# A change to a kernel

A Trainium2 kernel in raw Bass. Each change is traced through the code before it is run; then its result is given, and at the end why.

## The inputs

From the reference program:

~~~python
kernel_name = 'mk_seq_postln_d2_jaxref_r8_551b4a'
~~~

The reference program's inputs, by name, type and shape:

~~~text
L0_attn_x: float32 [4, 1024, 128]
L0_attn_W_dq: float32 [64, 128]
L0_attn_W_uq: float32 [128, 64]
L0_attn_W_dkv: float32 [64, 128]
L0_attn_W_uk: float32 [128, 64]
L0_attn_W_uv: float32 [128, 64]
L0_attn_W_o: float32 [128, 128]
L0_ffn_Wqkv: float32 [6, 128, 3072]
L0_ffn_q_scale: float32 [6, 64]
L0_ffn_k_scale: float32 [6, 64]
L0_ffn_Wo: float32 [6, 1024, 128]
L0_ffn_ln_g: float32 [6, 128]
L0_ffn_ln_b: float32 [6, 128]
L0_ffn_W1: float32 [6, 128, 682]
L0_ffn_b1: float32 [6, 682]
L0_ffn_W2: float32 [6, 341, 128]
L0_ffn_b2: float32 [6, 128]
L1_attn_dw_w: float32 [128, 1, 4]
L1_attn_dw_b: float32 [128]
L1_attn_pw_w: float32 [128, 128]
L1_attn_pw_b: float32 [128]
L1_attn_conv_gamma: float32 [128]
L1_attn_gru_gamma: float32 [128]
L1_attn_ff_gamma: float32 [128]
L1_attn_w_hg: float32 [4, 32, 96]
L1_attn_w_out: float32 [4, 48, 32]
L1_attn_w_gate: float32 [128, 341]
L1_attn_w_value: float32 [128, 341]
L1_attn_w_ff_out: float32 [341, 128]
L1_ffn_wqkv: float32 [2, 128, 1536]
L1_ffn_q_scale: float32 [2, 64]
L1_ffn_k_scale: float32 [2, 64]
L1_ffn_wo: float32 [2, 512, 128]
L1_ffn_ln_g: float32 [2, 128]
L1_ffn_ln_b: float32 [2, 128]
L1_ffn_w1: float32 [2, 128, 682]
L1_ffn_b1: float32 [2, 682]
L1_ffn_w2: float32 [2, 341, 128]
L1_ffn_b2: float32 [2, 128]
~~~

## The kernel

This version passes the check below. Parts that the changes do not touch are left out, as marked.

~~~python
from contextlib import ExitStack
import numpy as np
import concourse.bass as bass
from concourse import mybir
F32 = mybir.dt.float32
BF16 = mybir.dt.bfloat16
ALU = mybir.AluOpType
ACT = mybir.ActivationFunctionType
AX_X = mybir.AxisListType.X
ds = bass.ds
P = 128
SEQS, SEQ = 4, 1024
TOK = SEQS * SEQ
TILES = SEQ // P
HALF = 512
X0 = P
PAD = 3 * P
HD = 64
GH = 8
GW = GH * HD
SCRATCH = 10 * 1024
ARENA = 27 * 1024
LEAD = 4
MASKED = -1e30
OFF = -3e38
HID = int(P * 4 * 2 / 3)
HC = [114, 114, 113]
HO = [0, 114, 228]
NORM_EPS = 1e-5
MLA_HEADS, MLA_HD, MLA_LAT = 16, 8, 64
DI = 48
CONV = 4
LOCAL = {"L0": dict(layers=6, groups=2, window=32), "L1": dict(layers=2, groups=1, window=64)}
AHEAD = 3
ROPE_TILES = TILES + AHEAD
def after(n):
    return n + 1 + LEAD
class Machine:
# ... lines 39 to 42 left out
        sb = self.sb
        self.xa = sb("xa", [P, X0 + TOK + PAD])
        self.xb = sb("xb", [P, X0 + TOK])
        self.xres = sb("xres", [P, X0 + TOK])
        self.hn = sb("hn", [P, TOK + HALF])
        self.ident = sb("ident", [P, P])
# ... lines 49 to 52 left out
        self.ident_bf = sb("ident_bf", [P, P], BF16)
        self.arena = sb("arena", [P, ARENA])
        self.psum = ctx.enter_context(nc.psum_tensor("psum", [P, 8, HALF], F32))
    def sb(self, name, shape, dt=F32):
        return self.ctx.enter_context(self.nc.sbuf_tensor(name, shape, dt))
# ... lines 58 to 65 left out
    def sem(self, name):
        s = self.ctx.enter_context(self.nc.semaphore(name))
        self.sems.append(s)
        return s
    def settle(self, eng):
        eng.sem_inc(self.settled, 1)
    def phase_end(self):
        nums = sorted(s.num for s in self.sems)
        self.nc.all_engine_barrier(sems_to_clear=range(nums[0], nums[-1] + 1))
# ... lines 75 to 77 left out
        self.sq, at = m.carve(0, [P, 2, HALF])
        self.lnv, at = m.carve(at, [P, 2, HALF])
        self.y0, at = m.carve(at, [P, 2, HALF])
        self.t1, at = m.carve(at, [P, 2, HALF])
        self.t2, at = m.carve(at, [P, 2, HALF])
        self.t3, at = m.carve(at, [P, 2, HALF])
        self.un, at = m.carve(at, [P, 2, HALF])
        self.fl, at = m.carve(at, [P, 2, HALF])
# ... lines 86 to 96 left out
    def phase(self, kind, terms=None, src=None, gain=None, bias=None, out=None, out_at=0, out2=None, sp_work=None):
        nc, m, s = self.m.nc, self.m, self
        layer = kind == "layer"
# ... lines 100 to 108 left out
        def chunk(buf, n, at=X0):
# ... lines 110 to 201 left out
                def _(pool):
                    for n in range(CH):
                        pool.wait_ge(s.s_out, after(n))
                        nc.gpsimd.tensor_copy(chunk(out2, n, out_at), chunk(out, n, out_at))
        m.phase_end()
class Ffn:
    def __init__(self, m):
        self.m = m
        self.w1 = m.sb("ffn_w1", [P, 2 * HID])
        self.w2 = m.sb("ffn_w2", [HC[0], 3, P])
        self.vec = m.sb("ffn_vec", [P, 9])
        self.gate, at = m.carve(0, [HC[0], 3, HALF])
        self.u, at = m.carve(at, [HC[0], 3, HALF])
# ... lines 215 to 221 left out
    def load(self, sp, w1, w2, vec):
        sp.dma_start(self.w1[:, :], w1).then_inc(self.s_load, 16)
        sp.dma_start(self.w2[:, 0:2, :], w2[0:HO[2], :].rearrange("(c p) n -> p c n", c=2)).then_inc(self.s_load, 16)
        sp.dma_start(self.w2[0:HC[2], 2, :], w2[HO[2]:HID, :]).then_inc(self.s_load, 16)
        sp.dma_start(self.vec[:, :], vec).then_inc(self.s_load, 16)
        sp.wait_ge(self.s_load, 64)
    def phase(self, src, dst, func, sp_work=None, pool_work=None):
# ... lines 229 to 232 left out
        with nc.Block() as block:
# ... lines 234 to 260 left out
            def _(act):
                act.preload_act_table(func)
                act.sem_inc(s.s_gate, LEAD)
                with act.Fori(0, CH) as n:
                    for c in range(3):
                        act.wait_ge(s.s_gp, after(3 * n + c))
                        act.wait_ge(s.s_u, after(3 * (n - 1) + c))
                        nc.scalar.activation(s.gate[0:HC[c], c, :], gates[0:HC[c], c, :], func,
                                             bias=s.vec[0:HC[c], 6 + c:7 + c]).then_inc(s.s_gate, 1)
            @block.vector
            def _(dve):
                dve.sem_inc(s.s_u, LEAD)
                dve.sem_inc(s.s_x, LEAD)
                with dve.Fori(0, CH) as n:
                    for c in range(3):
# ... lines 276 to 278 left out
                        nc.vector.scalar_tensor_tensor(s.u[0:HC[c], c, :], avals[0:HC[c], c, :], s.vec[0:HC[c], 3 + c:4 + c],
                                                       s.gate[0:HC[c], c, :], ALU.add, ALU.mult).then_inc(s.s_u, 1)
                    dve.wait_ge(s.s_down, after(n))
                    here = ds(X0 + n * HALF, HALF)
                    nc.vector.scalar_tensor_tensor(dst[:, here], down, s.vec[:, 2:3], src[:, here],
                                                   ALU.add, ALU.add).then_inc(s.s_x, 1)
        m.phase_end()
class Windowed:
    U = 4
    def __init__(self, m):
        self.m = m
        sb, sem, U = m.sb, m.sem, self.U
        self.wqkv, top = m.carve(SCRATCH, [P, 2 * 3 * GW])
        self.wo, top = m.carve(top, [P, 8, P])
# ... lines 293 to 298 stand in the diff
        self.h, at = m.carve(0, [P, U, P])
        self.sq, at = m.carve(at, [P, 2 * GW])
        self.ssq = sb("att_ssq", [P, 2 * GH])
        self.lnv = sb("att_lnv", [P, 2 * GH])
        self.y0 = sb("att_y0", [P, 2 * GH])
        self.t1 = sb("att_t1", [P, 2 * GH])
        self.t2 = sb("att_t2", [P, 2 * GH])
        self.t3 = sb("att_t3", [P, 2 * GH])
        self.rinv = sb("att_rinv", [P, 2 * GH])
        self.qkn, at = m.carve(at, [P, 2, GW])
        self.qcos, at = m.carve(at, [P, GW])
        self.qsin, at = m.carve(at, [P, GW])
        self.kcos, at = m.carve(at, [P, GW])
        self.ksin, at = m.carve(at, [P, GW])
        self.qr, at = m.carve(at, [P, GW])
        self.kr, at = m.carve(at, [P, GW])
        self.qt, at = m.carve(at, [P, 4, P])
        self.kt, top = m.carve(top, [P, U, 4, 2, P])
        self.v, top = m.carve(top, [P, U, GH, HD])
        self.vc, top = m.carve(top, [P, 2, GH, HD])
        self.mx = sb("att_mx", [P, GH])
        self.e, at = m.carve(at, [P, 2, GH, P])
        self.et, at = m.carve(at, [P, GH, P])
        self.den = sb("att_den", [P, GH])
        self.rden = sb("att_rden", [P, GH])
        self.ot, at = m.carve(at, [P, 4, P])
        assert at <= SCRATCH
        self.s_tile_staged = sem("att_tile_staged")
        self.s_q_k_projected = sem("att_q_k_projected")
        self.s_v_projected = sem("att_v_projected")
        self.s_squared = sem("att_squared")
        self.s_squares_summed = sem("att_squares_summed")
        self.s_sums_clamped = sem("att_sums_clamped")
        self.s_sums_ln = sem("att_sums_ln")
        self.s_norm_guess = sem("att_norm_guess")
        self.s_newton1 = sem("att_newton1")
        self.s_newton2 = sem("att_newton2")
# ... lines 336 to 345 left out
        self.s_q_copied = sem("att_q_copied")
        self.s_k_copied = sem("att_k_copied")
        self.s_v_copied = sem("att_v_copied")
        self.s_scores = sem("att_scores")
        self.s_maxima = sem("att_maxima")
        self.s_less_maxima = sem("att_less_maxima")
        self.s_exp = sem("att_exp")
        self.s_weights_transposed = sem("att_weights_transposed")
        self.s_weights_copied = sem("att_weights_copied")
        self.s_values_weighted = sem("att_values_weighted")
        self.s_weights_summed = sem("att_weights_summed")
        self.s_reciprocals = sem("att_reciprocals")
        self.s_weights_divided = sem("att_weights_divided")
        self.s_output_copied = sem("att_output_copied")
        self.s_output_projected = sem("att_output_projected")
        self.s_output_added = sem("att_output_added")
        self.s_loaded = sem("att_loaded")
        self.s_tables_loaded = sem("att_tables_loaded")
    def load(self, sp, wqkv, wo, scale_qk):
        for dst, src in [(self.wqkv[:, 0:wqkv.shape[-1]], wqkv), (self.wo[:, 0:wo.shape[1], :], wo), (self.scale_qk[:, :, :], scale_qk)]:
            sp.dma_start(dst, src).then_inc(self.s_loaded, 16)
        sp.wait_ge(self.s_loaded, 16 * 3)
    def scale_tables(self, pool, loading=False):
        H2 = HD // 2
        if loading:
            pool.wait_ge(self.s_loaded, 16 * 3)
        for i, (side, swap) in enumerate([(0, False), (0, True), (1, False), (1, True)]):
# ... lines 373 to 377 left out
    def phase(self, G, W, sp_work=None):
        nc, m, s, U = self.m.nc, self.m, self, self.U
        NT = U // G
        BODIES = TILES // NT
        UNITS = SEQS * BODIES * U
        ps = m.psum
        p_qk, p_v = ps[:, 0:2, :], ps[:, 2, :]
        p_qt, p_kt = ps[:, 3, :], ps[:, 4, :]
        p_s = ps[:, 3:5, :]
        p_et = ps[:, 6:8, :]
        p_ot, p_wo = ps[:, 5, :], ps[:, 5, 0:P]
        H2 = HD // 2
# ... lines 390 to 393 left out
        def flat(ap):
            return ap.rearrange("p h t -> p (h t)")
        def split(k):
            return k // G, k % G
        def tile_of(j, k):
            return ds(j * NT + split(k)[0], 1)
# ... lines 400 to 408 left out
        def pe_v(pe, n, k):
            tile, g = split(k)
            pe.wait_ge(s.s_v_copied, after(n - 1))
            at = (2 * G + g) * GW
            nc.tensor.matmul(p_v, s.h[:, tile % NT, :], s.wqkv[:, at:at + GW], start=True, stop=True, skip_group_check=True).then_inc(s.s_v_projected, 1)
# ... lines 414 to 438 left out
        def pe_transpose_weights(pe, n, k):
            pe.wait_ge(s.s_weights_divided, after(n))
            for b in range(2):
                pe.wait_ge(s.s_weights_copied, after(2 * (n - 1) + b))
                for c in range(4):
                    mm = nc.tensor.transpose(p_et[:, b, c * P:(c + 1) * P], s.e[:, k % 2, 4 * b + c, :], m.ident[:, :])
                mm.then_inc(s.s_weights_transposed, 1)
# ... lines 446 to 455 left out
        def pe_project_out(pe, n, k):
            pe.wait_ge(s.s_output_copied, after(n))
            for c in range(4):
                mm = nc.tensor.matmul(p_wo, s.wo[:, 4 * split(k)[1] + c, :], s.ot[:, c, :], start=c == 0, stop=True, skip_group_check=True)
            mm.then_inc(s.s_output_projected, 1)
# ... lines 461 to 470 left out
        def act_squares(act, n):
            act.wait_ge(s.s_q_k_projected, after(n))
            act.wait_ge(s.s_squares_summed, after(n - 1))
            nc.scalar.activation(s.sq[:, :].rearrange("p (a c) -> p a c", a=2), p_qk, ACT.Square).then_inc(s.s_squared, 1)
        def act_guess(act, n):
            act.wait_ge(s.s_sums_clamped, after(n))
            nc.scalar.activation(s.lnv[:, :], s.ssq[:, :], ACT.Ln, scale=2.0 ** 16).then_inc(s.s_sums_ln, 1)
            act.wait_ge(s.s_sums_ln, after(n))
            act.wait_ge(s.s_norm_inverse, after(n - 1))
            nc.scalar.activation(s.y0[:, :], s.lnv[:, :], ACT.Exp, scale=-0.5, bias=8 * float(np.log(2.0))).then_inc(s.s_norm_guess, 1)
        def act_qk(act, n, k):
            act.wait_ge(s.s_q_k_transposed, after(n))
            act.wait_ge(s.s_scores, after(n - 1))
            nc.scalar.activation(flat(s.qt[:, :, :]), p_qt, ACT.Copy).then_inc(s.s_q_copied, 1)
            src = p_kt.rearrange("p (c t) -> p c t", c=4)
            nc.scalar.activation(s.kt[0:HD, k % U, :, 0, :], src[0:HD], ACT.Copy)
            nc.scalar.activation(s.kt[HD:P, k % U, :, 1, :], src[HD:P], ACT.Copy).then_inc(s.s_k_copied, 1)
        def act_v(act, n, k):
            act.wait_ge(s.s_v_projected, after(n))
            act.wait_ge(s.s_values_weighted, after(n - 2))
            act.wait_ge(s.s_v_copied, after(n - 1))
            nc.scalar.activation(s.vc[P - W:P, k % 2, :, :], s.v[P - W:P, (k - G) % U, :, :], ACT.Copy)
            nc.scalar.activation(s.vc[0:P - W, k % 2, :, :], heads(p_v)[0:P - W], ACT.Copy)
            nc.scalar.activation(s.v[:, k % U, :, :], heads(p_v), ACT.Copy).then_inc(s.s_v_copied, 1)
        def act_exp(act, n, k):
            act.wait_ge(s.s_less_maxima, after(n))
            nc.scalar.activation(s.e[:, k % 2, :, :], s.e[:, k % 2, :, :], ACT.Exp).then_inc(s.s_exp, 1)
        def act_weights(act, n):
            act.wait_ge(s.s_values_weighted, after(n - 1))
            for b in range(2):
                act.wait_ge(s.s_weights_transposed, after(2 * n + b))
                nc.scalar.activation(flat(s.et[:, 4 * b:4 * b + 4, :]), p_et[:, b, :], ACT.Copy).then_inc(s.s_weights_copied, 1)
        def act_out(act, n):
            act.wait_ge(s.s_values_weighted, after(n))
            act.wait_ge(s.s_output_projected, after(n - 1))
            nc.scalar.activation(flat(s.ot[:, :, :]), p_ot, ACT.Copy).then_inc(s.s_output_copied, 1)
        def dve_sums(dve, n):
            dve.wait_ge(s.s_squared, after(n))
            dve.wait_ge(s.s_newton1, after(n - 1))
            nc.vector.reduce_sum(s.ssq[:, :], heads(s.sq[:, :]), AX_X).then_inc(s.s_squares_summed, 1)
# ... lines 511 to 578 left out
        def pool_divide(pool, n, k):
            pool.wait_ge(s.s_reciprocals, after(n))
            nc.gpsimd.tensor_tensor(s.e[:, k % 2, :, :], s.e[:, k % 2, :, :], s.rden[:, :].unsqueeze(2).to_broadcast([P, GH, P]),
                                    ALU.mult).then_inc(s.s_weights_divided, 1)
        with nc.Block() as block:
# ... lines 584 to 642 left out
            def _(dve):
# ... lines 644 to 656 left out
                with dve.Fori(0, SEQS) as seq:
                    with dve.Fori(0, BODIES) as j:
                        for k in range(U):
                            bi = seq * BODIES + j
# ... lines 661 to 669 left out
            def _(pool):
                for x in (s.s_sums_clamped, s.s_newton1, s.s_newton2, s.s_newton3, s.s_norm_inverse, s.s_k_cos, s.s_k_sin, s.s_k_rotated, s.s_weights_divided):
                    pool.sem_inc(x, LEAD)
                pool.sem_inc(s.s_output_copied, LEAD - 1)
                nc.gpsimd.memset(s.ot[:, :, :], 0.0).then_inc(s.s_output_copied, 1)
# ... lines 675 to 680 left out
                pool_divide(pool, 0, 0)
                with pool.Fori(0, SEQS) as seq:
                    with pool.Fori(0, BODIES) as j:
                        for k in range(U):
                            n = (seq * BODIES + j) * U + k
                            pool_rotate(pool, n + 2, j, k + 2)
# ... lines 687 to 692 stand in the diff
    TERMS = 6 * MLA_HD
    HB = 4
    UNITS = SEQS * MLA_HEADS // HB
    VW = MLA_HD + 1
    RING = (0, 1, 7)
    WEIGH = 6
    QUADS = [(0, b) for b in range(4)] + [(1, b) for b in range(8)]
    PIECES = [(3, 0), (2, 0), (1, 0), (0, 0), (7, 0), (7, 1), (6, 0), (5, 0), (4, 0), (6, 1), (5, 1), (4, 1)]
    def __init__(self, m):
        self.m = m
        sem = m.sem
        self.qs, at = self.wide(0)
        self.ks, at = self.wide(at)
        self.e, at = m.carve(at, [P, 8, HALF])
        self.oc, at = m.carve(at, [P, 2, HALF])
        self.y, at = m.carve(at, [P, TILES, P])
        self.mx0, at = m.carve(at, [P, 16])
        self.mxp, at = m.carve(at, [P, 2, 16])
        self.mx1, at = m.carve(at, [P, 16])
        self.rden, at = m.carve(at, [P, 4, self.HB])
        stage, at = self.bf(at, 2 * HALF)
        self.stage = stage.rearrange("p (s t) -> p s t", s=2)
        self.w = {}
        top = 0
        for name, rows in (("dq", 64), ("uqT", 64), ("dkv", 64), ("uk", P), ("uv", P), ("oT", P), ("aT", P), ("a", P),
                           ("keT", 64), ("kw", P), ("ve", 64), ("vw", P)):
            ap, top = m.carve(top, [P, P])
            self.w[name] = ap[0:rows]
        self.part, top = self.bf(top, 2 * 3 * HALF)
        self.rest, top = m.carve(top, [P, 2, HALF])
        self.rest2, top = m.carve(top, [P, 2, HALF])
        self.xt, top = m.carve(top, [P, SEQ])
# ... lines 725 to 727 left out
        self.s_weights_copied = sem("mla_weights_copied")
# ... lines 729 to 745 left out
        self.s_scores = sem("mla_scores")
        self.s_exp = sem("mla_exp")
        self.s_values_weighted = sem("mla_values_weighted")
        self.s_weighed_copied = sem("mla_weighed_copied")
        self.s_reciprocals = sem("mla_reciprocals")
# ... lines 751 to 753 left out
        ap, at = self.bf(at, MLA_HEADS // 2 * SEQ)
# ... lines 755 to 761 left out
            def _(sp):
                for name in ("dq", "uqT", "dkv", "uk", "uv", "oT"):
                    sp.dma_start(w[name][:, 0:widths.get(name, P)], t["mla_" + name]).then_inc(s.s_weights_loaded, 16)
# ... lines 765 to 773 left out
            def _(dve):
                for i, (name, a, _) in enumerate(steps):
                    dve.wait_ge(s.s_weights_multiplied, i + 1)
                    nc.vector.tensor_copy(w[name], m.psum[0:widths.get(a, P), 0, 0:P]).then_inc(s.s_weights_copied, 1)
# ... lines 778 to 780 left out
        scale = float(MLA_HD) ** -0.5
# ... lines 782 to 853 left out
    def attention(self, scratch):
        nc, m, s = self.m.nc, self.m, self
        HB, U, K, SPAN = self.HB, self.UNITS, len(self.QUADS), TILES // 2
        ps, row = m.psum, self.TERMS
# ... lines 858 to 860 left out
            def _(dve):
                nc.vector.memset(s.ks[32:64, :, :], 1.0)
                nc.vector.memset(ps[:, self.WEIGH, :], 0.0)
            @block.gpsimd
            def _(pool):
                nc.gpsimd.memset(s.ks[96:P, :, :], 1.0)
# ... lines 867 to 1124 left out
class Gru:
# ... lines 1126 to 1128 left out
        sb, sem = m.sb, m.sem
        self.taps, top = m.carve(SCRATCH, [P, CONV, P])
# ... lines 1131 to 1160 left out
            def _(sp):
                for dst, name in ((s.pwt, "gru_pwT"), (s.cols[:, 0:9], "gru_cols"), (s.w_hg, "gru_hg"), (s.w_out, "gru_out")):
                    sp.dma_start(dst, t[name]).then_inc(s.s_loaded, 16)
# ... lines 1164 to 1173 left out
            def _(pe):
                pe.wait_ge(s.s_loaded, 64)
                nc.tensor.matmul(m.psum[:, 0, 0:1], s.pwt[:, :], s.cols[:, 4:5], start=True, stop=True).then_inc(s.s_bias_product, 1)
# ... lines 1177 to 1205 left out
    def recurrence(self):
        nc, m, s, R = self.m.nc, self.m, self, self.ROWS
        hid, gate, down = m.psum[0:R, 0:2, :], m.psum[0:R, 2:4, :], m.psum[:, 4:6, :]
        with nc.Block() as block:
# ... lines 1210 to 1245 left out
            def _(dve):
                for x in (s.s_hidden_floor, s.s_hidden_value, s.s_values, s.s_states, s.s_added):
                    dve.sem_inc(x, LEAD)
                def add(n, half):
                    dve.wait_ge(s.s_states_projected, after(n))
                    here = ds(X0 + n * HALF, HALF)
                    nc.vector.tensor_tensor(m.xa[:, here], down[:, half, :], m.xb[:, here], ALU.add).then_inc(s.s_added, 1)
                with dve.Fori(0, SEQS) as seq:
                    for half in range(2):
# ... lines 1255 to 1259 left out
                        nc.vector.scalar_tensor_tensor(s.v[:, :, :], hid, 0.0, s.g[:, :, :], ALU.max, ALU.add).then_inc(s.s_hidden_value, 1)
                        dve.wait_ge(s.s_hidden_value, after(n))
                        dve.wait_ge(s.s_sigmoid_gate, after(n))
                        nc.vector.tensor_tensor(s.g[:, :, :], s.v[:, :, :], s.sg[:, :, :], ALU.mult).then_inc(s.s_values, 1)
# ... lines 1264 to 1267 left out
                        for c in range(2):
                            ins = nc.vector.tensor_tensor_scan(s.h[:, half, c, :], s.a[:, c, :], s.g[:, c, :],
                                                               0.0 if half == 0 else s.h[:, 0, c, HALF - 1:HALF], ALU.mult, ALU.add)
                        ins.then_inc(s.s_states, 1)
                        add(n, half)
        m.phase_end()
def shape_constants():
# ... lines 1275 to 1279 left out
    out = {"squares": np.concatenate(parts, 1).astype(f)}
    i = np.arange(P)
    for name, c in LOCAL.items():
        W = c["window"]
        lag = i[:, None] - i[None, :]
        own = np.where((lag >= 0) & (lag <= W), 0, MASKED)
# ... lines 1286 to 1291 stand in the diff
        t = np.arange(SEQ, dtype=f)
        freqs = t[:, None] * inv_freq[None, :]
        base = ((half + f(0.4 * HD)) / f(1.4 * HD)).astype(f)
        power = ((t - f(SEQ // 2)) / f(W // 2)).astype(f)
        scale = (base[None, :] ** power[:, None]).astype(f)
        cos, sin = np.cos(freqs).astype(f), np.sin(freqs).astype(f)
        tabs = []
# ... lines 1299 to 1302 left out
    keep = np.ones((P, ROPE_TILES), f)
# ... lines 1304 to 1310 left out
def ffn_vectors(gain, bias, b2, b1):
    import numpy as np
    L = gain.shape[0]
# ... lines 1314 to 1319 left out
def local_layout(d, pre, up):
    import numpy as np
    qk = np.stack([d[f"{pre}_ffn_q_scale"], d[f"{pre}_ffn_k_scale"]], 1)
    names = ("Wqkv", "Wo", "W1", "b1", "W2", "b2") if up else ("wqkv", "wo", "w1", "b1", "w2", "b2")
    wqkv, wo, w1, b1, w2, b2 = (d[f"{pre}_ffn_{n}"] for n in names)
# ... lines 1325 to 1331 left out
def gru_layout(d):
# ... lines 1333 to 1337 left out
    wo = np.zeros((2 * DI, 2, P), np.float32)
    for h in range(heads):
        pair, col = h // 2, (h % 2) * DI
        hg[h * hd:(h + 1) * hd, pair, col:col + DI] = g["w_hg"][h, :, 0:DI]
        hg[h * hd:(h + 1) * hd, 2 + pair, col:col + DI] = g["w_hg"][h, :, DI:]
        wo[col:col + DI, pair, h * hd:(h + 1) * hd] = g["w_out"][h]
    return {"gru_pwT": g["pw_w"].T, "gru_cols": cols, "gru_hg": hg, "gru_out": wo,
            "gru_w1": np.concatenate([g["w_value"], g["w_gate"]], 1), "gru_w2": g["w_ff_out"], "gru_vec": np.zeros((P, 9), np.float32)}
def build(nc, t, out, stages=("mla", "L0", "gru", "L1")):
# ... lines 1347 to 1352 stand in the diff
        halves = m.arena[:, 0:6 * P]
        zeroed = m.sem("zeroed")
        with nc.Block() as block:
            @block.sync
            def _(sp):
                n = 0
                for dst, src in [(m.ident, 0), (m.center, 1), (m.center_a, 2), (m.center_b, 3), (m.mean, 4)]:
                    sp.dma_start(dst[:, :], t["squares"][:, src * P:(src + 1) * P]).then_inc(loaded, 16)
                sp.dma_start(att.keep[:, :], t["keep"]).then_inc(loaded, 16)
                sp.dma_start(halves, t["halves"]).then_inc(loaded, 16)
                sp.dma_start(m.xa[:, X0:X0 + TOK], t["xT"]).then_inc(loaded, 16)
                sp.dma_start(m.xres[:, X0:X0 + TOK], t["xT"]).then_inc(loaded, 16)
# ... lines 1365 to 1378 left out
        def family_load(pre):
            def load(sp):
                sp.dma_start(att.rope[:, :, :, :], t["rope_" + pre]).then_inc(att.s_tables_loaded, 16)
                sp.dma_start(m.hn[:, 0:masks], t["masks_" + pre]).then_inc(att.s_tables_loaded, 16)
                att.load(sp, *(ap[0] for ap in family_arrays(pre)))
                sp.wait_ge(att.s_tables_loaded, 32)
            return load
        def windowed_family(pre):
            c = LOCAL[pre]
            G, L = c["groups"], c["layers"]
            def load(layer):
                return lambda sp: att.load(sp, *(ap[ds(layer, 1)][0] for ap in family_arrays(pre)))
            with nc.Block() as block:
                @block.scalar
                def _(act):
                    nc.scalar.activation(att.mask[:, :], m.hn[:, 0:P], ACT.Copy)
# ... lines 1395 to 1409 stand in the diff
        def outer_norm(sp_work=None):
            norm.phase("layer", terms=[(m.center, m.xres, False), (m.center, m.xa, False)], out=m.xa, out_at=X0, out2=m.xres, sp_work=sp_work)
        if "mla" in stages:
            mla.weights(t)
            mla.projections(scratch)
            mla.attention(scratch)
            norm.phase("layer", terms=[(m.center, m.xres, False), (m.center, m.xb, False)], out=m.xa, out_at=X0, out2=m.xres,
                       sp_work=family_load("L0"))
# ... lines 1418 to 1428 left out
                def _(sp):
                    ffn.load(sp, t["gru_w1"], t["gru_w2"], t["gru_vec"])
# ... lines 1431 to 1441 left out
        with nc.Block() as block:
            @block.sync
            def _(sp):
                sp.dma_start(out, m.xa[:, X0:X0 + TOK]).then_inc(stored, 16)
                sp.wait_ge(stored, 16)
def host_arrays(d):
# ... lines 1448 to 1454 stand in the diff
              "mla_uk": d["L0_attn_W_uk"], "mla_uv": d["L0_attn_W_uv"], "mla_oT": d["L0_attn_W_o"].T})
    a.update(shape_constants())
    return {k: np.ascontiguousarray(v) for k, v in a.items()}
def kernel(**inputs):
    import concourse.bacc as bacc
    from concourse.bass_utils import run_bass_kernel_spmd
# ... lines 1461 to 1467 left out
~~~

## The check

Each version is built for the chip and then run in the instruction-level simulator with its race detector on. The run must end, and the outputs must be finite and agree with the reference within bounds. A version can fail by a data race, a semaphore race, a deadlock, NaN or inf, wrong values, a read of memory that it has not written, or a refusal by the build. The simulator fills memory that was never written with NaN and refuses most reads of bytes that still belong to an earlier tile.

## Change 1, to the kernel above

~~~diff
--- before.py
+++ after.py
@@ -293,6 +293,7 @@
         self.scale_qk = sb("att_scale_qk", [P, 2, HD])
         self.rope, top = m.carve(top, [P, 4, ROPE_TILES, HD])
         self.rope_l, top = m.carve(top, [P, 4, ROPE_TILES, HD])
+        self.tables_end = top
         self.mask = sb("att_mask", [P, P], BF16)
         self.mask_p = sb("att_mask_prior", [P, ROPE_TILES, HD], BF16)
         self.keep = sb("att_keep", [P, ROPE_TILES])
@@ -687,6 +688,398 @@
                             pool_clamp(pool, n + 3)
                             pool_newton(pool, n + 3)
                             pool_divide(pool, n + 1, k + 1)
+        m.phase_end()
+class Banded:
+    U = 4
+    G = 2
+    NT = 2
+    W = 32
+    BLOCKS = P // 32
+    def __init__(self, m, att):
+        self.m, self.att = m, att
+        sb, sem = m.sb, m.sem
+        top = att.tables_end
+        self.kt, top = m.carve(top, [P, 3 * 1024])
+        self.vt, top = m.carve(top, [P, self.U, 2, 4, HD])
+        self.vs, top = m.carve(top, [P, 2, 2, 4, HD])
+        self.h, at = m.carve(0, [P, self.NT, P])
+        self.sq, at = m.carve(at, [P, 2 * GW])
+        self.cos, at = m.carve(at, [P, 2, GW])
+        self.sin, at = m.carve(at, [P, 2, GW])
+        self.qkr, at = m.carve(at, [P, 2, GW])
+        self.qt, at = m.carve(at, [P, 4, P])
+        self.e, at = m.carve(at, [P, 2, 4, P])
+        self.et, at = m.carve(at, [P, 4, P])
+        self.ot, at = m.carve(at, [P, 4, P])
+        assert at <= SCRATCH
+        self.ssq, self.lnv, self.y0, self.t1, self.t2, self.rinv = att.ssq, att.lnv, att.y0, att.t1, att.t2, att.rinv
+        self.mx, self.den, self.rden = att.mx, att.den, att.rden
+        self.s_tile_staged = sem("band_tile_staged")
+        self.s_projected = sem("band_q_k_projected")
+        self.s_squared = sem("band_squared")
+        self.s_cos = sem("band_cos")
+        self.s_roped = sem("band_roped")
+        self.s_squares_summed = sem("band_squares_summed")
+        self.s_sums_clamped = sem("band_sums_clamped")
+        self.s_sums_ln = sem("band_sums_ln")
+        self.s_guess = sem("band_guess")
+        self.s_newton1 = sem("band_newton1")
+        self.s_newton2 = sem("band_newton2")
+        self.s_inverse = sem("band_inverse")
+        self.s_rotated = sem("band_rotated")
+        self.s_normalised = sem("band_normalised")
+        self.s_transposed = sem("band_q_k_transposed")
+        self.s_q_copied = sem("band_q_copied")
+        self.s_k_copied = sem("band_k_copied")
+        self.s_scores = sem("band_scores")
+        self.s_maxima = sem("band_maxima")
+        self.s_less_maxima = sem("band_less_maxima")
+        self.s_exp = sem("band_exp")
+        self.s_weights_summed = sem("band_weights_summed")
+        self.s_reciprocals = sem("band_reciprocals")
+        self.s_weights_divided = sem("band_weights_divided")
+        self.s_weights_transposed = sem("band_weights_transposed")
+        self.s_weights_copied = sem("band_weights_copied")
+        self.s_v_projected = sem("band_v_projected")
+        self.s_v_copied = sem("band_v_copied")
+        self.s_v_shifted = sem("band_v_shifted")
+        self.s_values_weighted = sem("band_values_weighted")
+        self.s_output_copied = sem("band_output_copied")
+        self.s_output_projected = sem("band_output_projected")
+        self.s_output_added = sem("band_output_added")
+    def phase(self, sp_work=None):
+        nc, m, s, att = self.m.nc, self.m, self, self.att
+        U, G, NT, NB = self.U, self.G, self.NT, self.BLOCKS
+        BODIES = TILES // NT
+        UNITS = SEQS * BODIES * U
+        H2 = HD // 2
+        SHIFTS = 16 * 6
+        ps = m.psum
+        p_qk, p_v, p_qt, p_kt, p_et = ps[:, 0:2, :], ps[:, 2, :], ps[:, 3, :], ps[:, 4, :], ps[:, 7, :]
+        p_wo = ps[:, 2, 0:P]
+        p_s = ps[:, 5:7, 0:GW // 2].rearrange("p b (c t) -> p b c t", t=HD)
+        def flat(ap):
+            return ap.rearrange("p h t -> p (h t)")
+        def split(k):
+            return k // G, k % G
+        def tile_of(j, k):
+            return ds(j * NT + split(k)[0], 1)
+        def k_place(k, block):
+            tile, g = split(k % U)
+            b = (tile * NB + block) % (NT * NB)
+            return 1024 * g + 512 * (b % 2) + 128 * (b // 2)
+        def pe_qk(pe, bi, k):
+            n = bi * U + k
+            tile, g = split(k)
+            pe.wait_ge(s.s_tile_staged, after(bi * NT + tile))
+            pe.wait_ge(s.s_squared, after(n - 1))
+            pe.wait_ge(s.s_roped, after(n - 1))
+            for side in range(2):
+                at = (side * G + g) * GW
+                mm = nc.tensor.matmul(ps[:, side, :], s.h[:, tile % NT, :], att.wqkv[:, at:at + GW], start=True, stop=True, skip_group_check=True)
+            mm.then_inc(s.s_projected, 1)
+        def pe_transpose(pe, n):
+            pe.wait_ge(s.s_normalised, after(n))
+            pe.wait_ge(s.s_q_copied, after(n - 1))
+            pe.wait_ge(s.s_k_copied, after(n - 1))
+            for side, bank in ((0, p_qt), (1, p_kt)):
+                for c in range(4):
+                    mm = nc.tensor.transpose(bank[:, c * P:(c + 1) * P], s.qkr[:, side, c * P:(c + 1) * P], m.ident[:, :])
+            mm.then_inc(s.s_transposed, 1)
+        def pe_scores(pe, n, j, k):
+            pe.wait_ge(s.s_less_maxima, after(n - 1))
+            pe.wait_ge(s.s_q_copied, after(n))
+            pe.wait_ge(s.s_k_copied, after(n))
+            m.settle(pe)
+            for p in range(2):
+                nc.tensor.matmul(ps[:, 5 + p, 0:GW // 2], m.ident_bf[:, :], att.mask_p[:, tile_of(j, k), :].to_broadcast([P, 4, HD]),
+                                 start=True, stop=True, skip_group_check=True)
+            for c in range(4):
+                for b in range(NB):
+                    even, odd = (b, b - 1) if b % 2 == 0 else (b - 1, b)
+                    at, to = k_place(k, even), k_place(k, odd)
+                    step = to - at
+                    for p in range(2):
+                        rows = slice(HD * p, HD * (p + 1))
+                        keys = s.kt[rows, at + 32 * c:at + 32 * c + 2 * step].rearrange("p (s x) -> p s x", s=2)[:, :, 0:32]
+                        mm = nc.tensor.matmul(ps[32 * b:32 * (b + 1), 5 + p, HD * c:HD * (c + 1)], s.qt[rows, c, 32 * b:32 * (b + 1)], keys,
+                                              start=False, stop=True, skip_group_check=True)
+            mm.then_inc(s.s_scores, 1)
+        def pe_transpose_weights(pe, n, k):
+            pe.wait_ge(s.s_weights_divided, after(n))
+            pe.wait_ge(s.s_weights_copied, after(n - 1))
+            for c in range(4):
+                mm = nc.tensor.transpose(p_et[:, c * P:(c + 1) * P], s.e[:, k % 2, c, :], m.ident[:, :])
+            mm.then_inc(s.s_weights_transposed, 1)
+        def pe_v(pe, n, k):
+            tile, g = split(k)
+            pe.wait_ge(s.s_v_copied, after(n - 1))
+            pe.wait_ge(s.s_output_added, after(n - 2))
+            for b in range(2):
+                for p in range(2):
+                    at = (2 * G + g) * GW + p * GW // 2
+                    mm = nc.tensor.matmul(ps[HD * p:HD * (p + 1), 2, b * GW // 2:(b + 1) * GW // 2], s.h[:, tile % NT, HD * b:HD * (b + 1)],
+                                          att.wqkv[:, at:at + GW // 2], start=True, stop=True, skip_group_check=True)
+            mm.then_inc(s.s_v_projected, 1)
+        def pe_values(pe, n, k):
+            pe.wait_ge(s.s_v_copied, after(n))
+            pe.wait_ge(s.s_v_shifted, SHIFTS * after(n))
+            pe.wait_ge(s.s_weights_copied, after(n))
+            pe.wait_ge(s.s_output_copied, after(n - 1))
+            for c in range(4):
+                for b in range(NB):
+                    for p in range(2):
+                        rows, out = slice(HD * p, HD * (p + 1)), slice(HD * (b % 2), HD * (b % 2 + 1))
+                        v = s.vt[rows, k % U, b // 2, c, :] if b % 2 else s.vs[rows, k % 2, b // 2, c, :]
+                        at = GW // 2 + HD * c + 32 * (b // 2)
+                        mm = nc.tensor.matmul(ps[out, 5 + p, at:at + 32], v, s.et[rows, c, 32 * b:32 * (b + 1)], start=True, stop=True, skip_group_check=True)
+            mm.then_inc(s.s_values_weighted, 1)
+        def pe_project_out(pe, n, k):
+            pe.wait_ge(s.s_output_copied, after(n))
+            pe.wait_ge(s.s_v_copied, after(n + 1))
+            for c in range(4):
+                mm = nc.tensor.matmul(p_wo, att.wo[:, 4 * split(k)[1] + c, :], s.ot[:, c, :], start=c == 0, stop=True, skip_group_check=True)
+            mm.then_inc(s.s_output_projected, 1)
+        def act_stage(act, bi, j, k):
+            tile = split(k)[0]
+            slot = tile % NT
+            col = X0 + (bi * NT + tile) * P
+            act.wait_ge(s.s_v_projected, after(bi * U + k - U + G - 1))
+            m.settle(act)
+            nc.scalar.activation(s.h[0:64, slot, :], m.xa[0:64, ds(col, P)], ACT.Copy)
+            nc.scalar.activation(s.h[64:P, slot, 1:P], m.xa[64:P, ds(col, P - 1)], ACT.Copy)
+            nc.scalar.activation(s.h[64:P, slot, 0:1], m.xa[64:P, ds(col - 1, 1)], ACT.Copy,
+                                 scale=att.keep[64:P, tile_of(j, k)]).then_inc(s.s_tile_staged, 1)
+        def act_squares(act, n):
+            act.wait_ge(s.s_projected, after(n))
+            act.wait_ge(s.s_squares_summed, after(n - 1))
+            nc.scalar.activation(s.sq[:, :].rearrange("p (a c) -> p a c", a=2), p_qk, ACT.Square).then_inc(s.s_squared, 1)
+        def act_guess(act, n):
+            act.wait_ge(s.s_sums_clamped, after(n))
+            act.wait_ge(s.s_guess, after(n - 1))
+            nc.scalar.activation(s.lnv[:, :], s.ssq[:, :], ACT.Ln, scale=2.0 ** 16).then_inc(s.s_sums_ln, 1)
+            act.wait_ge(s.s_sums_ln, after(n))
+            act.wait_ge(s.s_inverse, after(n - 1))
+            nc.scalar.activation(s.y0[:, :], s.lnv[:, :], ACT.Exp, scale=-0.5, bias=8 * float(np.log(2.0))).then_inc(s.s_guess, 1)
+        def act_qk(act, n, k):
+            act.wait_ge(s.s_transposed, after(n))
+            act.wait_ge(s.s_scores, after(n - 1))
+            nc.scalar.activation(flat(s.qt[:, :, :]), p_qt, ACT.Copy).then_inc(s.s_q_copied, 1)
+            src = p_kt.rearrange("p (c i s t) -> p c i s t", c=4, i=2, s=2)
+            for slot in range(2):
+                at = k_place(k, slot)
+                ins = nc.scalar.activation(s.kt[:, at:at + 256].rearrange("p (i c t) -> p c i t", i=2, c=4), src[:, :, :, slot, :], ACT.Copy)
+            ins.then_inc(s.s_k_copied, 1)
+        def act_exp(act, n, k):
+            act.wait_ge(s.s_less_maxima, after(n))
+            nc.scalar.activation(s.e[:, k % 2, :, :], s.e[:, k % 2, :, :], ACT.Exp).then_inc(s.s_exp, 1)
+        def act_weights(act, n):
+            act.wait_ge(s.s_weights_transposed, after(n))
+            act.wait_ge(s.s_values_weighted, after(n - 1))
+            nc.scalar.activation(flat(s.et[:, :, :]), p_et, ACT.Copy).then_inc(s.s_weights_copied, 1)
+        def act_v(act, n, k):
+            act.wait_ge(s.s_v_projected, after(n))
+            act.wait_ge(s.s_values_weighted, after(n - 2))
+            nc.scalar.activation(s.vt[:, k % U, :, :, :].rearrange("p b c d -> p (b c d)"), p_v, ACT.Copy).then_inc(s.s_v_copied, 1)
+        def act_out(act, n):
+            act.wait_ge(s.s_values_weighted, after(n))
+            act.wait_ge(s.s_output_projected, after(n - 1))
+            for p in range(2):
+                for odd in range(2):
+                    dst = s.ot[HD * p:HD * (p + 1), :, :].rearrange("p c (i o t) -> p c i o t", i=2, o=2)[:, :, :, odd, :]
+                    src = ps[HD * odd:HD * (odd + 1), 5 + p, GW // 2:GW].rearrange("p (c i t) -> p c i t", c=4, i=2)
+                    ins = nc.scalar.activation(dst, src, ACT.Copy)
+            ins.then_inc(s.s_output_copied, 1)
+        def dve_rope(dve, n, j, k):
+            dve.wait_ge(s.s_projected, after(n))
+            dve.wait_ge(s.s_rotated, after(n - 1))
+            src = p_qk.rearrange("p a (h d) -> p a h d", d=HD)
+            tabs = att.rope_l[:, :, tile_of(j, k), :].rearrange("p (a f) t d -> p a f (t d)", a=2)
+            nc.vector.tensor_tensor(s.cos[:, :, :].rearrange("p a (h d) -> p a h d", d=HD), src,
+                                    tabs[:, :, 0, :].unsqueeze(2).to_broadcast([P, 2, GH, HD]), ALU.mult).then_inc(s.s_cos, 1)
+            to = s.sin[:, :, :].rearrange("p a (h d) -> p a h d", d=HD)
+            for a in range(2):
+                ins = nc.vector.tensor_tensor(to[:, :, :, a * H2:(a + 1) * H2], src[:, :, :, (1 - a) * H2:(2 - a) * H2],
+                                              tabs[:, :, 1, a * H2:(a + 1) * H2].unsqueeze(2).to_broadcast([P, 2, GH, H2]), ALU.mult)
+            ins.then_inc(s.s_roped, 1)
+        def dve_sums(dve, n):
+            dve.wait_ge(s.s_squared, after(n))
+            dve.wait_ge(s.s_newton1, after(n - 1))
+            nc.vector.reduce_sum(s.ssq[:, :], s.sq[:, :].rearrange("p (h d) -> p h d", d=HD), AX_X).then_inc(s.s_squares_summed, 1)
+            dve.wait_ge(s.s_squares_summed, after(n))
+            nc.vector.tensor_scalar(s.ssq[:, :], s.ssq[:, :], 1e-24, None, ALU.max).then_inc(s.s_sums_clamped, 1)
+        def dve_newton(dve, n):
+            dve.wait_ge(s.s_guess, after(n))
+            dve.wait_ge(s.s_newton2, after(n - 1))
+            nc.vector.tensor_tensor(s.t1[:, :], s.ssq[:, :], s.y0[:, :], ALU.mult).then_inc(s.s_newton1, 1)
+            dve.wait_ge(s.s_newton1, after(n))
+            dve.wait_ge(s.s_inverse, after(n - 1))
+            nc.vector.scalar_tensor_tensor(s.t2[:, :], s.t1[:, :], -0.5, s.y0[:, :], ALU.mult, ALU.mult).then_inc(s.s_newton2, 1)
+            dve.wait_ge(s.s_newton2, after(n))
+            dve.wait_ge(s.s_normalised, after(n - 1))
+            nc.vector.scalar_tensor_tensor(s.rinv[:, :], s.t2[:, :], 1.5, s.y0[:, :], ALU.add, ALU.mult).then_inc(s.s_inverse, 1)
+        def dve_maxima(dve, n, k):
+            dve.wait_ge(s.s_scores, after(n))
+            dve.wait_ge(s.s_less_maxima, after(n - 1))
+            mx = s.mx[:, :].rearrange("p (b c) -> p b c", b=2)
+            nc.vector.reduce_max(mx, p_s, AX_X).then_inc(s.s_maxima, 1)
+            dve.wait_ge(s.s_maxima, after(n))
+            dve.wait_ge(s.s_weights_transposed, after(n - 2))
+            to = s.e[:, k % 2, :, :].rearrange("p c (b t) -> p b c t", b=2)
+            nc.vector.tensor_tensor(to, p_s, mx.unsqueeze(3).to_broadcast([P, 2, 4, HD]), ALU.subtract).then_inc(s.s_less_maxima, 1)
+        def dve_weight_sums(dve, n, k):
+            dve.wait_ge(s.s_exp, after(n))
+            dve.wait_ge(s.s_reciprocals, after(n - 1))
+            nc.vector.reduce_sum(s.den[:, :], flat(s.e[:, k % 2, :, :]).rearrange("p (h t) -> p h t", t=HD), AX_X).then_inc(s.s_weights_summed, 1)
+            dve.wait_ge(s.s_weights_summed, after(n))
+            dve.wait_ge(s.s_weights_divided, after(n - 1))
+            nc.vector.reciprocal(s.rden[:, :], s.den[:, :]).then_inc(s.s_reciprocals, 1)
+        def dve_add(dve, n, bi, k):
+            tile, g = split(k)
+            dve.wait_ge(s.s_output_projected, after(n))
+            here = ds(X0 + (bi * NT + tile) * P, P)
+            if g:
+                dve.wait_ge(s.s_output_added, after(n - 1))
+            nc.vector.tensor_tensor(m.xb[:, here], p_wo, (m.xb if g else m.xa)[:, here], ALU.add).then_inc(s.s_output_added, 1)
+        def pool_rotate(pool, n):
+            pool.wait_ge(s.s_roped, after(n))
+            pool.wait_ge(s.s_transposed, after(n - 1))
+            nc.gpsimd.tensor_tensor(flat(s.qkr[:, :, :]), flat(s.cos[:, :, :]), flat(s.sin[:, :, :]), ALU.add).then_inc(s.s_rotated, 1)
+        def pool_normalise(pool, n):
+            pool.wait_ge(s.s_inverse, after(n))
+            pool.wait_ge(s.s_rotated, after(n))
+            qk = flat(s.qkr[:, :, :]).rearrange("p (h d) -> p h d", d=HD)
+            nc.gpsimd.tensor_tensor(qk, qk, s.rinv[:, :].unsqueeze(2).to_broadcast([P, 2 * GH, HD]), ALU.mult).then_inc(s.s_normalised, 1)
+        def pool_divide(pool, n, k):
+            pool.wait_ge(s.s_reciprocals, after(n))
+            e = flat(s.e[:, k % 2, :, :]).rearrange("p (h t) -> p h t", t=HD)
+            nc.gpsimd.tensor_tensor(e, e, s.rden[:, :].unsqueeze(2).to_broadcast([P, GH, HD]), ALU.mult).then_inc(s.s_weights_divided, 1)
+        def sp_shift(sp, n, k):
+            k %= U
+            before = (k - G) % U
+            sp.wait_ge(s.s_v_copied, after(n))
+            sp.wait_ge(s.s_values_weighted, after(n - 2))
+            m.settle(sp)
+            for p in range(2):
+                first, second = slice(HD * p, HD * p + 32), slice(HD * p + 32, HD * (p + 1))
+                sp.dma_start(s.vs[first, k % 2, :, :, :], s.vt[first, k, :, :, :]).then_inc(s.s_v_shifted, 16)
+                sp.dma_start(s.vs[second, k % 2, 1, :, :], s.vt[second, k, 0, :, :]).then_inc(s.s_v_shifted, 16)
+                sp.dma_start(s.vs[second, k % 2, 0, :, :], s.vt[second, before, 1, :, :]).then_inc(s.s_v_shifted, 16)
+        with nc.Block() as block:
+            @block.sync
+            def _(sp):
+                sp.sem_inc(s.s_v_shifted, SHIFTS * LEAD)
+                if sp_work:
+                    sp_work(sp)
+                sp_shift(sp, 0, 0)
+                with sp.Fori(0, SEQS) as seq:
+                    with sp.Fori(0, BODIES) as j:
+                        for k in range(U):
+                            sp_shift(sp, (seq * BODIES + j) * U + k + 1, k + 1)
+                sp.wait_ge(s.s_v_shifted, SHIFTS * after(UNITS))
+            @block.tensor
+            def _(pe):
+                for x in (s.s_projected, s.s_transposed, s.s_scores, s.s_weights_transposed, s.s_v_projected, s.s_values_weighted):
+                    pe.sem_inc(x, LEAD)
+                pe.sem_inc(s.s_output_projected, LEAD - 1)
+                pe_qk(pe, 0, 0)
+                pe_qk(pe, 0, 1)
+                pe_transpose(pe, 0)
+                pe_scores(pe, 0, 0, 0)
+                pe_qk(pe, 0, 2)
+                pe_transpose(pe, 1)
+                pe_v(pe, 0, 0)
+                with pe.Fori(0, SEQS) as seq:
+                    with pe.Fori(0, BODIES) as j:
+                        for k in range(U):
+                            bi = seq * BODIES + j
+                            n = bi * U + k
+                            pe_scores(pe, n + 1, j, k + 1)
+                            pe_qk(pe, bi, k + 3)
+                            pe_project_out(pe, n - 1, k - 1)
+                            pe_transpose_weights(pe, n, k)
+                            pe_transpose(pe, n + 2)
+                            pe_v(pe, n + 1, k + 1)
+                            pe_values(pe, n, k)
+                pe_project_out(pe, UNITS - 1, U - 1)
+            @block.scalar
+            def _(act):
+                for x in (s.s_tile_staged, s.s_squared, s.s_sums_ln, s.s_guess, s.s_q_copied, s.s_k_copied, s.s_exp, s.s_weights_copied, s.s_v_copied):
+                    act.sem_inc(x, LEAD)
+                act_stage(act, 0, 0, 0)
+                act.preload_act_table_set("natural_log_exp_and_others")
+                act_squares(act, 0)
+                act_guess(act, 0)
+                act_squares(act, 1)
+                act_qk(act, 0, 0)
+                act_guess(act, 1)
+                act_stage(act, 0, 0, 2)
+                act_exp(act, 0, 0)
+                act_squares(act, 2)
+                act_qk(act, 1, 1)
+                act_v(act, 0, 0)
+                act_guess(act, 2)
+                with act.Fori(0, SEQS) as seq:
+                    with act.Fori(0, BODIES) as j:
+                        for k in range(U):
+                            bi = seq * BODIES + j
+                            n = bi * U + k
+                            if (k + 3) % G == 0:
+                                act_stage(act, bi, j, k + 3)
+                            act_exp(act, n + 1, k + 1)
+                            act_squares(act, n + 3)
+                            act_weights(act, n)
+                            act_qk(act, n + 2, k + 2)
+                            act_v(act, n + 1, k + 1)
+                            act_guess(act, n + 3)
+                            act_out(act, n)
+            @block.vector
+            def _(dve):
+                for x in (s.s_cos, s.s_roped, s.s_squares_summed, s.s_sums_clamped, s.s_newton1, s.s_newton2, s.s_inverse, s.s_maxima,
+                          s.s_less_maxima, s.s_weights_summed, s.s_reciprocals):
+                    dve.sem_inc(x, LEAD)
+                dve.sem_inc(s.s_output_added, LEAD - 1)
+                dve_rope(dve, 0, 0, 0)
+                dve_sums(dve, 0)
+                dve_newton(dve, 0)
+                dve_rope(dve, 1, 0, 1)
+                dve_sums(dve, 1)
+                dve_newton(dve, 1)
+                dve_maxima(dve, 0, 0)
+                dve_weight_sums(dve, 0, 0)
+                dve_rope(dve, 2, 0, 2)
+                dve_sums(dve, 2)
+                with dve.Fori(0, SEQS) as seq:
+                    with dve.Fori(0, BODIES) as j:
+                        for k in range(U):
+                            bi = seq * BODIES + j
+                            n = bi * U + k
+                            dve_newton(dve, n + 2)
+                            dve_maxima(dve, n + 1, k + 1)
+                            dve_weight_sums(dve, n + 1, k + 1)
+                            dve_add(dve, n - 1, bi, k - 1)
+                            dve_rope(dve, n + 3, j, k + 3)
+                            dve_sums(dve, n + 3)
+                dve_add(dve, UNITS - 1, SEQS * BODIES - 1, U - 1)
+            @block.gpsimd
+            def _(pool):
+                for x in (s.s_rotated, s.s_normalised, s.s_weights_divided):
+                    pool.sem_inc(x, LEAD)
+                pool.sem_inc(s.s_output_copied, LEAD - 1)
+                nc.gpsimd.memset(s.ot[:, :, :], 0.0).then_inc(s.s_output_copied, 1)
+                pool_rotate(pool, 0)
+                pool_normalise(pool, 0)
+                pool_rotate(pool, 1)
+                pool_normalise(pool, 1)
+                pool_divide(pool, 0, 0)
+                pool_rotate(pool, 2)
+                with pool.Fori(0, SEQS) as seq:
+                    with pool.Fori(0, BODIES) as j:
+                        for k in range(U):
+                            n = (seq * BODIES + j) * U + k
+                            pool_normalise(pool, n + 2)
+                            pool_divide(pool, n + 1, k + 1)
+                            pool_rotate(pool, n + 3)
         m.phase_end()
 class Mla:
     PART_Q, PART_K = [0, 0, 1, 0, 2, 1], [0, 1, 0, 2, 0, 1]
@@ -1286,6 +1679,13 @@
         prior = np.full((P, ROPE_TILES, HD), OFF)
         prior[0:W, :, 0:W] = np.where(i[:W, None] <= i[None, :W], 0, MASKED)[:, None, :]
         prior[:, [0, TILES]] = OFF
+        if W == 32:
+            b, k = i // 32, np.arange(HD)
+            own = (k[None, :] // 32) == (b[:, None] % 2)
+            after_query, before_window = k[None, :] % 32 > i[:, None] % 32, k[None, :] % 32 < i[:, None] % 32
+            prior[:, :, :] = np.where(np.where(own, after_query, before_window), MASKED, 0)[:, None, :]
+            prior[0:32, [0, TILES], 32:64] = MASKED
+            own = np.zeros((P, P))
         out["masks_" + name] = np.concatenate([own, prior.reshape(P, -1)], 1).astype(f)
         half = np.arange(0, HD, 2, dtype=f)
         inv_freq = (f(1.0) / f(10000.0) ** (half / f(HD))).astype(f)
@@ -1347,6 +1747,7 @@
     with ExitStack() as ctx:
         m = Machine(nc, ctx)
         norm, ffn, att, mla, gru = Norm(m), Ffn(m), Windowed(m), Mla(m), Gru(m)
+        band = Banded(m, att)
         loaded = ctx.enter_context(nc.semaphore("loaded"))
         stored = ctx.enter_context(nc.semaphore("stored"))
         scratch = nc.dram_tensor("parts", (2, 3, P, TOK), BF16, kind="Internal").ap()
@@ -1395,15 +1796,23 @@
                     nc.scalar.activation(att.mask_p[:, :, :], m.hn[:, P:masks].rearrange("p (t d) -> p t d", d=HD), ACT.Copy)
                 @block.vector
                 def _(dve):
-                    nc.vector.memset(att.kt[:, :, :, :, :], 0.0)
-                    nc.vector.memset(att.v[:, :, :, :], 0.0)
+                    if G == Banded.G:
+                        nc.vector.memset(band.kt[:, :], 0.0)
+                        nc.vector.memset(band.vt[:, :, :, :, :], 0.0)
+                    else:
+                        nc.vector.memset(att.kt[:, :, :, :, :], 0.0)
+                        nc.vector.memset(att.v[:, :, :, :], 0.0)
                     nc.vector.memset(m.hn[:, TOK:TOK + HALF], 0.0)
                 @block.gpsimd
                 def _(pool):
                     att.scale_tables(pool)
             m.phase_end()
             with nc.Fori(0, L) as layer:
-                att.phase(G, c["window"], sp_work=lambda sp: ffn.load(sp, *(t[pre + "_" + n][ds(layer, 1)][0] for n in ("w1", "w2", "vec"))))
+                load_ffn = lambda sp: ffn.load(sp, *(t[pre + "_" + n][ds(layer, 1)][0] for n in ("w1", "w2", "vec")))
+                if G == Banded.G:
+                    band.phase(sp_work=load_ffn)
+                else:
+                    att.phase(G, c["window"], sp_work=load_ffn)
                 norm.phase("layer", terms=[(m.center_a, m.xb, False), (m.center_b, m.xb, True)], gain=ffn.vec[:, 0:1],
                            bias=ffn.vec[:, 1:2], out=m.hn)
                 ffn.phase(m.xb, m.xa, ACT.Gelu, sp_work=load(layer + 1), pool_work=lambda pool: att.scale_tables(pool, loading=True))
@@ -1448,7 +1857,9 @@
     import numpy as np
     d = {k: np.asarray(v) for k, v in d.items()}
     a = {"xT": d["L0_attn_x"].reshape(TOK, P).T}
-    a.update(local_layout(d, "L0", True))
+    w = d["L0_ffn_Wqkv"].reshape(LOCAL["L0"]["layers"], P, 3, 2, 4, 2, HD)
+    w = np.concatenate([w[:, :, 0:2], w[:, :, 2:3].transpose(0, 1, 2, 3, 5, 4, 6).reshape(w[:, :, 2:3].shape)], 2)
+    a.update(local_layout(d | {"L0_ffn_Wqkv": w.reshape(d["L0_ffn_Wqkv"].shape)}, "L0", True))
     a.update(local_layout(d, "L1", False))
     a.update(gru_layout(d))
     a.update({"mla_dq": d["L0_attn_W_dq"], "mla_uqT": d["L0_attn_W_uq"].T, "mla_dkv": d["L0_attn_W_dkv"],
~~~

### Trace

1. Hunks in order.
- `Windowed` gains `tables_end`.
- New class `Banded`: kt, vt and vs are carved above the tables, scratch buffers from 0; it adds 33 semaphores and uses PSUM banks 0 to 7.
- `shape_constants` gets another mask for W == 32.
- `build` creates `band`, zeroes band.kt and band.vt, and runs `band.phase` for L0.
- `host_arrays` reorders the V columns of L0.

2. Space. The arena holds 27648 words. tables_end = 10240 + 3072 + 1024 + 2816 + 2816 = 19968. kt reaches 23040, vt 25088, vs 26112. Scratch ends at 6912, under 10240. Both fit, with 1536 words left above vs.

3. Does the key slice run outside kt? `k_place` gives at most 1024 + 512 + 384. For b = 0 of tile 0, even is block 0 (place 0) and odd is block -1, which is place 7: 896. The slice ends at 1024 + 96 + 1792 = 2912 for g = 1, below 3072. For b = 3, even 2 sits at 128 and odd 3 at 640, step 512. The step is always positive. kt is fully zeroed before the first layer, so no unwritten bytes are read.

4. Do the masks fit this key order? Columns 0-31 are the even block and 32-63 the odd one. `own` holds where k//32 equals b%2, so even b has its own keys first. Own keys are masked when k > q, previous keys when k < q, which is lag over 32. Block 0 of tile 0 masks columns 32:64, also at TILES, which `tile_of(3, 4)` = 8 reaches. The masked positions agree with window 32.

5. V layout. `pe_v` puts heads of parity p on partitions 64p, tokens 64b on, columns (c, d); the host transpose to (p, c) supplies this. Odd b takes vt rows directly: b = 3 gives tokens 64 to 127. Even b takes vs: rows 0-31 are block b, rows 32-63 block b-1, and half 0 takes them from slot (k-2)%4, half 1. `act_out` puts block 2i+odd at the right columns. The V layout is right if the orders hold.

6. Normalisation after rotation: rotation is linear within a head and rinv is per head, so they commute. cos, sin, qkr, ssq, y0, t1, t2 and rinv each have a wait for the previous reader, such as `s_rotated, after(n - 1)` before cos.

7. Operands. PE row tiles p = 0 and 1 write banks 5 and 6 apart, output partitions start at 0/32/64/96, and the pool touches no PSUM. All are legal.

8. Deadlock, prologue and n = 0. `pe_project_out(-1)` waits s_output_copied ≥ 4, met by LEAD-1 plus the memset, and v_copied ≥ 5, met by `act_v(act, 0, 0)`. `act_stage(…, 4)` at k = 1 waits for v of unit 4bi+1, issued one trip earlier. pe_v(n+1) waits output_added(n-1), which DVE reaches after exp(n+1), which needs only scores(n+1), first in the PE trip. Last trip: sp_shift(64) waits v_copied(64), which act_v(n+1) gives. No cycle is found.

9. Banks 5 and 6 hold scores in columns 0:256 and weighted values in 256:512. Can pe_values(n) write while DVE reads scores n+1? pe_values(n) waits `s_weights_copied, after(n)`. On ACT that copy follows act_exp(n+1), which waits s_less_maxima(n+1). That pair is ordered.

10. The other pair: pe_scores(n+1) writes bank 5 while act_out(n-1) reads bank 5. pe_scores waits less_maxima(n), q_copied(n+1) and k_copied(n+1). ACT issues act_qk(n+1) before act_out(n-1) in trip n-1, so none of these covers act_out(n-1). `m.settle(pe)` only increments. Example: scores(2) against act_out(0). The bytes are disjoint, but the Trainium skill's PSUM page says a TensorE write and a ScalarE read of one bank and quadrant collide whatever the columns. The bank pair is unordered. ACT squares and DVE rope also read banks 0 and 1 together, both after only s_projected(n).

11. DMA semaphore. Each `sp_shift` starts six DMAs, all with `then_inc(s.s_v_shifted, 16)`. pe_values(n) waits `SHIFTS * after(n)`, that is 96*(n+5); for n = 0 this is 480 = 384 + 96. Is shift(1) ordered behind the landing of shift(0)? sp_shift(1) waits v_copied(1) = 6 and values_weighted(-1) = 4, the latter met by LEAD.

12. v_copied(1) comes from act_v(1), which waits v_projected(1), values_weighted(-1), then copies. pe_v(1) waits v_copied(0) and output_added(-1). Nothing in this chain waits on s_v_shifted. The first wait on it is in pe_values(0), issued after pe_v(1). So all twelve DMAs of shifts 0 and 1 can be in flight together.

13. Consequence: the count 480 can be filled partly by shift(1). If one DMA of shift(0) still misses some of its 16, early engine completions of shift(1)'s DMAs can supply them, and pe_values(0) reads vs slot 0 before it has landed. The Trainium skill's DMA page warns of two DMAs in flight on one semaphore and says completion is not FIFO per issuing engine.

14. Middle trip n = 20: sp_shift(21) waits v_copied(21) and values_weighted(19). The latter covers shift(19) only, so shift(20) may still be open. The same hole exists every trip. Only the final wait, at 96*after(64), takes a full total.

15. Remaining buffers. vt slot k is rewritten at n+4 after values(n+2), which waited for shift(n+2), its last reader. ot, p_wo and bank 2 are held by output_projected, v_copied and output_added. dve_add(-1) touches xb columns 0:128; who fills them is in lines left out.

16. Weighing. Space and progress hold. Two order faults remain: the shared running count of s_v_shifted, met at unit 0 and structural in every trip, and the bank sharing of step 10, first possible at scores(2) and dependent on bank-level detection. The shared count is met first and fits a wait that different increments can meet. The forecast is a semaphore race, with a bank conflict as the next candidate.

Verdict before the run: it fails with a semaphore race (chance of passing: 32 in 100).

### Result

The version failed with a data race.

~~~text
PsumBankConflict: PSUM bank conflict (core 0): DVE READ(psum) and the earlier Activation READ(psum) both use PSUM bank 0, partitions 0-31, and nothing orders them: the earlier instruction is Activation instruction #938 and engine DVE is only synchronized with Activation instructions through #937.
Prior Instruction I-13022 : ACT Activation wait:S[band_squares_summed]>=4 out=[dt.float32@arena_set+256:[[27648, 128], [1, 1024]]] in=[dt.float32@psum_set:[[4096, 128], [1, 1024]], 0, 1, 0] func=ActivationFunctionType.Square  update:S[band_squared]++1
Current Instruction I-13301 : DVE TensorTensor wait:S[band_rotated]>=4 out=[dt.float32@arena_set+1280:[[27648, 128], [1, 1024]]] in=[dt.float32@psum_set:[[4096, 128], [1, 1024]], dt.float32@arena_set+17152:[[27648, 128], [1408, 2], [0, 8], [1, 64]]] op=AluOpType.mult  update:S[band_cos]++1
~~~

## Why change 1 failed

Another version passed the same check. Against the failing version (the hunks that bear on the fault; 6 others are left out):

~~~diff
--- before.py
+++ after.py
@@ -742,7 +742,7 @@
         self.s_weights_copied = sem("band_weights_copied")
         self.s_v_projected = sem("band_v_projected")
         self.s_v_copied = sem("band_v_copied")
-        self.s_v_shifted = sem("band_v_shifted")
+        self.s_v_shifted = [sem(f"band_v_shifted{i}") for i in range(2)]
         self.s_values_weighted = sem("band_values_weighted")
         self.s_output_copied = sem("band_output_copied")
         self.s_output_projected = sem("band_output_projected")
@@ -788,6 +788,7 @@
             mm.then_inc(s.s_transposed, 1)
         def pe_scores(pe, n, j, k):
             pe.wait_ge(s.s_less_maxima, after(n - 1))
+            pe.wait_ge(s.s_output_copied, after(n - 2))
             pe.wait_ge(s.s_q_copied, after(n))
             pe.wait_ge(s.s_k_copied, after(n))
             m.settle(pe)
@@ -821,11 +822,13 @@
                     mm = nc.tensor.matmul(ps[HD * p:HD * (p + 1), 2, b * GW // 2:(b + 1) * GW // 2], s.h[:, tile % NT, HD * b:HD * (b + 1)],
                                           att.wqkv[:, at:at + GW // 2], start=True, stop=True, skip_group_check=True)
             mm.then_inc(s.s_v_projected, 1)
-        def pe_values(pe, n, k):
+        def pe_values(pe, n, bi, k):
             pe.wait_ge(s.s_v_copied, after(n))
-            pe.wait_ge(s.s_v_shifted, SHIFTS * after(n))
+            pe.wait_ge(s.s_v_shifted[k % 2], SHIFTS * after(bi * (U // 2) + k // 2))
             pe.wait_ge(s.s_weights_copied, after(n))
             pe.wait_ge(s.s_output_copied, after(n - 1))
+            pe.wait_ge(s.s_less_maxima, after(n + 1))
+            m.settle(pe)
             for c in range(4):
                 for b in range(NB):
                     for p in range(2):
@@ -891,7 +894,7 @@
                     ins = nc.scalar.activation(dst, src, ACT.Copy)
             ins.then_inc(s.s_output_copied, 1)
         def dve_rope(dve, n, j, k):
-            dve.wait_ge(s.s_projected, after(n))
+            dve.wait_ge(s.s_squared, after(n))
             dve.wait_ge(s.s_rotated, after(n - 1))
             src = p_qk.rearrange("p a (h d) -> p a h d", d=HD)
             tabs = att.rope_l[:, :, tile_of(j, k), :].rearrange("p (a f) t d -> p a f (t d)", a=2)
@@ -958,17 +961,19 @@
             k %= U
             before = (k - G) % U
             sp.wait_ge(s.s_v_copied, after(n))
+            m.settle(sp)
             sp.wait_ge(s.s_values_weighted, after(n - 2))
             m.settle(sp)
             for p in range(2):
                 first, second = slice(HD * p, HD * p + 32), slice(HD * p + 32, HD * (p + 1))
-                sp.dma_start(s.vs[first, k % 2, :, :, :], s.vt[first, k, :, :, :]).then_inc(s.s_v_shifted, 16)
-                sp.dma_start(s.vs[second, k % 2, 1, :, :], s.vt[second, k, 0, :, :]).then_inc(s.s_v_shifted, 16)
-                sp.dma_start(s.vs[second, k % 2, 0, :, :], s.vt[second, before, 1, :, :]).then_inc(s.s_v_shifted, 16)
+                sp.dma_start(s.vs[first, k % 2, :, :, :], s.vt[first, k, :, :, :]).then_inc(s.s_v_shifted[k % 2], 16)
+                sp.dma_start(s.vs[second, k % 2, 1, :, :], s.vt[second, k, 0, :, :]).then_inc(s.s_v_shifted[k % 2], 16)
+                sp.dma_start(s.vs[second, k % 2, 0, :, :], s.vt[second, before, 1, :, :]).then_inc(s.s_v_shifted[k % 2], 16)
         with nc.Block() as block:
             @block.sync
             def _(sp):
-                sp.sem_inc(s.s_v_shifted, SHIFTS * LEAD)
+                sp.sem_inc(s.s_v_shifted[0], SHIFTS * LEAD)
+                sp.sem_inc(s.s_v_shifted[1], SHIFTS * LEAD)
                 if sp_work:
                     sp_work(sp)
                 sp_shift(sp, 0, 0)
@@ -976,7 +981,7 @@
                     with sp.Fori(0, BODIES) as j:
                         for k in range(U):
                             sp_shift(sp, (seq * BODIES + j) * U + k + 1, k + 1)
-                sp.wait_ge(s.s_v_shifted, SHIFTS * after(UNITS))
+                sp.wait_ge(s.s_v_shifted[0], SHIFTS * after(UNITS // 2))
             @block.tensor
             def _(pe):
                 for x in (s.s_projected, s.s_transposed, s.s_scores, s.s_weights_transposed, s.s_v_projected, s.s_values_weighted):
@@ -985,8 +990,8 @@
                 pe_qk(pe, 0, 0)
                 pe_qk(pe, 0, 1)
                 pe_transpose(pe, 0)
+                pe_qk(pe, 0, 2)
                 pe_scores(pe, 0, 0, 0)
-                pe_qk(pe, 0, 2)
                 pe_transpose(pe, 1)
                 pe_v(pe, 0, 0)
                 with pe.Fori(0, SEQS) as seq:
~~~

The fault is in `dve_rope`, which waits `dve.wait_ge(s.s_projected, after(n))` before reading `p_qk`, PSUM banks 0 and 1. `act_squares` also waits `act.wait_ge(s.s_projected, after(n))` and reads the same `p_qk`. One matmul increment releases both engines, and nothing orders one read after the other.

The message shows unit 0: I-13022 waits `band_squares_summed` >= 4, which is after(-1), and I-13301 waits `band_rotated` >= 4, also after(-1). Its outputs are `arena_set+256` (sq) and `+1280` (cos). DVE is synchronized with Activation only through #937, and the square is #938.

The rule is printed in the message and in the Trainium skill's PSUM page: two engines may not use one bank and quadrant at once, reads against reads included.

The repair makes `dve_rope` wait `dve.wait_ge(s.s_squared, after(n))`. That increment fires when the square completes, and the square itself waited for the projection, so both conditions hold. In the other direction, `pe_qk` waits `s_roped` of the unit before, so the next square comes after the rope read. This cures the overlap.

A chip could return wrong data here if the two reads overlap: the page reports ScalarE-read with VectorE-read on one bank raising the error on 20 of 20 executes, with colliding readers mostly getting wrong data. This kernel was not run on a chip.

The trace in hindsight. Step 10 wrote down the real pair, "ACT squares and DVE rope also read banks 0 and 1 together, both after only s_projected(n)", and then left it. Step 16 ranked only the scores against `act_out` pair as a bank conflict, "first possible at scores(2)", and put the shared count ahead of it. `act_squares(act, 0)` and `dve_rope(dve, 0, 0, 0)` stand in the prologues, released by the same increment, before any `pe_values`. That showed which fault comes first.

Step 15 is also weak: it says values(n+2) had "waited for shift(n+2)", though step 13 had shown that count proves no landing. Step 14 has the same flaw where it says that `values_weighted(19)` "covers shift(19) only": shift(20) can fill that count too, so it proves the landing of neither.

The other two faults were not run alone. By the code and the DMA page the shared count is real. The passing version has neither: it keeps one semaphore per parity, where shift(n+2) waits values(n), which needs shift(n)'s full count. `pe_scores` there also waits `s_output_copied, after(n - 2)`, which covers the scores(2) against `act_out(0)` case.

To carry over. When new code gives ScalarE and VectorE the same PSUM bank after one shared producer, check for a wait between the two readers, and rank such a pair by the first prologue unit that reaches it.
